# A change to a kernel

A Trainium2 kernel in Tile for eight cores. Each change is traced through the code before it is run; then its result is given, and at the end why.

## The reference

~~~python
import numpy as np
import jax
import jax.numpy as jnp
def _softmax(x, axis=-1):
    return jax.nn.softmax(x, axis=axis)
def _gelu(x):
    return jax.nn.gelu(x, approximate=True)
def _silu(x):
    return jax.nn.silu(x)
def _sigmoid(x):
    return jax.nn.sigmoid(x)
def _layernorm(x, axis=-1, eps=1e-05):
    m = jnp.mean(x, axis=axis, keepdims=True)
    v = jnp.var(x, axis=axis, keepdims=True)
    return (x - m) / jnp.sqrt(v + eps)
def _scatter_add(tgt, idx, src, axis=0):
    return tgt.at[idx].add(src)
def _segment_sum(src, seg, n):
    return jax.ops.segment_sum(src, seg, n)
kernel_name = 'mk_adj_preln_d2_adj_r2_79a6ce'
def setup_float32(seed: int=0):
    np.random.seed(seed)
    _w = jnp.asarray
    def _rec_inputs():
        import jax
        import jax.numpy as jnp
        _gk = jax.random.key(0)
        x = -0.000929 + 1 * jax.random.normal(jax.random.fold_in(_gk, 1), (4096, 128), jnp.float32)
        _w = (1.0 + jnp.arange(4096, dtype=jnp.float32)) ** (-0.5)
        _w = _w / _w.mean()
        _pij = jnp.clip(0.000488281 * _w[:, None] * _w[None, :], 0.0, 1.0)
        _a = jax.random.uniform(jax.random.fold_in(_gk, 2), (4096, 4096)) < _pij
        _af = _a.astype(jnp.float32)
        adj = _af
        return (x, adj)
    x, adj = _rec_inputs()
    def _L0_gnn_setup():
        import jax, jax.numpy as jnp
        import numpy as np
        N_BLOCKS = 16
        BLOCK = 256
        N = N_BLOCKS * BLOCK
        E = 128
        LAYER_NUM = 2
        NEG = -9000000000000000.0
        def _build_adj():
            filter_num = [BLOCK] * N_BLOCKS
            adj = np.zeros((N, N), dtype=np.float32)
            row = last = filter_num[0]
            for num in filter_num:
                adj[row:row + num, row - last:row] = 1.0
                row += num
                last = num
            np.fill_diagonal(adj, 0.0)
            return adj
        def _gat_layer(h, adj, W, b):
            n, e = h.shape
            att = jnp.matmul(h, h.T) / jnp.sqrt(jnp.asarray(e, h.dtype))
            A = jnp.where(adj > 0, att, jnp.asarray(NEG, h.dtype))
            A = jax.nn.softmax(A, axis=1)
            d = jnp.arange(n)
            A = A * 0.5
            A = A.at[d, d].add(0.5)
            nf1 = jnp.sum(adj[:, 0] != 0)
            mask = d < nf1
            A = jnp.where(mask[:, None], 0.0, A)
            A = A.at[d, d].set(jnp.where(mask, 1.0, A[d, d]))
            h_new = jnp.matmul(h, W.T) + b
            return jax.nn.relu(jnp.matmul(A, h_new))
        key = jax.random.key(0)
        k_h, k_w0, k_w1 = jax.random.split(key, 3)
        h = jax.random.normal(k_h, (N, E), dtype=jnp.float32)
        adj = jnp.asarray(_build_adj())
        s = 1.0 / np.sqrt(E)
        W0 = jax.random.normal(k_w0, (E, E), dtype=jnp.float32) * s
        b0 = jnp.zeros((E,), dtype=jnp.float32)
        W1 = jax.random.normal(k_w1, (E, E), dtype=jnp.float32) * s
        b1 = jnp.zeros((E,), dtype=jnp.float32)
        return {'h': h, 'adj': adj, 'W0': W0, 'b0': b0, 'W1': W1, 'b1': b1}
    _L0_gnn_all = _L0_gnn_setup()
    _L0_gnn_in = {k: v for k, v in _L0_gnn_all.items() if k in ('W0', 'b0', 'W1', 'b1')}
    del _L0_gnn_all
    def _L1_gnn_setup():
        import jax, jax.numpy as jnp
        import numpy as np
        N = 4096
        D_IN = 128
        D_OUT = 128
        key = jax.random.key(0)
        k1, k2, k3, k4 = jax.random.split(key, 4)
        x = jax.random.normal(k1, (N, D_IN), dtype=jnp.float32)
        adj = jax.random.uniform(k2, (N, N), dtype=jnp.float32)
        W = jax.random.normal(k3, (D_OUT, D_IN), dtype=jnp.float32) * (1.0 / np.sqrt(D_IN))
        b = jax.random.normal(k4, (D_OUT,), dtype=jnp.float32) * 0.01
        return {'x': x, 'adj': adj, 'W': W, 'b': b}
    _L1_gnn_all = _L1_gnn_setup()
    _L1_gnn_in = {k: v for k, v in _L1_gnn_all.items() if k in ('W', 'b')}
    del _L1_gnn_all
    return {'x': x, 'adj': adj, 'L0_gnn_W0': _L0_gnn_in['W0'], 'L0_gnn_b0': _L0_gnn_in['b0'], 'L0_gnn_W1': _L0_gnn_in['W1'], 'L0_gnn_b1': _L0_gnn_in['b1'], 'L1_gnn_W': _L1_gnn_in['W'], 'L1_gnn_b': _L1_gnn_in['b']}
def reference_float32(x, adj, L0_gnn_W0, L0_gnn_b0, L0_gnn_W1, L0_gnn_b1, L1_gnn_W, L1_gnn_b):
    import jax
    import jax.numpy as jnp
    def _L0_gnn_ref(h, adj, W0, b0, W1, b1):
        import jax, jax.numpy as jnp
        import numpy as np
        N_BLOCKS = 16
        BLOCK = 256
        N = N_BLOCKS * BLOCK
        E = 128
        LAYER_NUM = 2
        NEG = -9000000000000000.0
        def _build_adj():
            filter_num = [BLOCK] * N_BLOCKS
            adj = np.zeros((N, N), dtype=np.float32)
            row = last = filter_num[0]
            for num in filter_num:
                adj[row:row + num, row - last:row] = 1.0
                row += num
                last = num
            np.fill_diagonal(adj, 0.0)
            return adj
        def _gat_layer(h, adj, W, b):
            n, e = h.shape
            att = jnp.matmul(h, h.T) / jnp.sqrt(jnp.asarray(e, h.dtype))
            A = jnp.where(adj > 0, att, jnp.asarray(NEG, h.dtype))
            A = jax.nn.softmax(A, axis=1)
            d = jnp.arange(n)
            A = A * 0.5
            A = A.at[d, d].add(0.5)
            nf1 = jnp.sum(adj[:, 0] != 0)
            mask = d < nf1
            A = jnp.where(mask[:, None], 0.0, A)
            A = A.at[d, d].set(jnp.where(mask, 1.0, A[d, d]))
            h_new = jnp.matmul(h, W.T) + b
            return jax.nn.relu(jnp.matmul(A, h_new))
        x = _gat_layer(h, adj, W0, b0)
        x = _gat_layer(x, adj, W1, b1)
        return x
    def _L1_gnn_ref(x, adj, W, b):
        import jax, jax.numpy as jnp
        import numpy as np
        N = 4096
        D_IN = 128
        D_OUT = 128
        a_hat = adj + jnp.eye(adj.shape[0], dtype=adj.dtype)
        d_inv_sqrt = jnp.sum(a_hat, axis=1) ** (-0.5)
        a_norm = a_hat * d_inv_sqrt[:, None] * d_inv_sqrt[None, :]
        out = a_norm @ x
        out = out @ W.T + b
        return out
    h = jnp.maximum(_layernorm(x, axis=-1), 0.0)
    x = x + _L0_gnn_ref(h, adj, L0_gnn_W0, L0_gnn_b0, L0_gnn_W1, L0_gnn_b1)
    h = jnp.maximum(_layernorm(x, axis=-1), 0.0)
    x = x + _L1_gnn_ref(h, adj, L1_gnn_W, L1_gnn_b)
    return x
_drawn_inputs = setup_float32
def setup_float32(seed=0):
    import zlib
    import numpy as np
    out = dict(_drawn_inputs(seed))
    spreads = {'L0_gnn_b0': (0.0, 0.1), 'L0_gnn_b1': (0.0, 0.1)}
    factors = {'L1_gnn_b': 6.759}
    for name, (base, spread) in spreads.items():
        noise = np.random.default_rng([zlib.crc32(name.encode()), seed]).standard_normal(out[name].shape)
        drawn = base * np.exp(spread * noise) if base else spread * noise
        out[name] = jnp.asarray(drawn.astype(out[name].dtype))
    for name, factor in factors.items():
        out[name] = (out[name] * factor).astype(out[name].dtype)
    return out
def setup_inputs():
    return {k: jnp.asarray(v).astype(jnp.bfloat16) for k, v in setup_float32(0).items()}
def reference(**inputs):
    out = reference_float32(**{k: v.astype(jnp.float32) for k, v in inputs.items()})
    return jax.tree.map(lambda v: v.astype(jnp.bfloat16), out)
~~~

## The kernel

This version passes the check below.

~~~python
import concourse.bass as bass
from concourse import mybir
from concourse.masks import make_identity
BF = mybir.dt.bfloat16
F32 = mybir.dt.float32
ALU = mybir.AluOpType
ACTF = mybir.ActivationFunctionType
GROUPS = [list(range(8))]
N, E, P, R, T = 4096, 128, 128, 8, 4
OWN = N // R
W1 = 130
SCALE = 1.0 / float(E) ** 0.5
EPS = 1e-5
def input_shard_spec():
    row = ("core_a", "core_b", "hbm")
    return {"x": (row, None), "adj": (row, None)}
def allgather(tc, dst, src):
    with tc.collective(replica_groups=GROUPS, shared_outs=[dst], sems=1) as cc:
        inc = cc.remote_dma_broadcast_einops(dst, src, remote_sem=cc.sems[0], repeat="R p f -> S p R f")
        cc.wait_inc(cc.sems[0], inc, acquire=[dst])
def kernel(tc, ins, outs):
    nc = tc.nc
    x, adj, out = ins["x"], ins["adj"], outs[0]
    V, S, PE, G = nc.vector, nc.scalar, nc.tensor, nc.gpsimd
    with (
        tc.tile_pool(name="sb", bufs=1) as sb,
        tc.tile_pool(name="wk", bufs=3) as wk,
        tc.tile_pool(name="pa", bufs=2, space=bass.MemoryType.PSUM) as pa,
        tc.tile_pool(name="pt", bufs=2, space=bass.MemoryType.PSUM) as pt,
        tc.tile_pool(name="pg", bufs=1, space=bass.MemoryType.PSUM) as pg,
    ):
        x_sb = sb.tile([P, T, E], BF, name="x_sb")
        nc.sync.dma_start(out=x_sb[:], in_=x[:, :].rearrange("(t p) e -> p t e", p=P))
        wn = sb.tile([P, 3, E], BF, name="wn")
        bB = sb.tile([P, 3, E], BF, name="bB")
        bT = sb.tile([P, 3, 1], BF, name="bT")
        for k, (wk_, bk_) in enumerate((("L0_gnn_W0", "L0_gnn_b0"), ("L0_gnn_W1", "L0_gnn_b1"), ("L1_gnn_W", "L1_gnn_b"))):
            nc.scalar.dma_start(out=wn[:, k, :], in_=ins[wk_][:, :])
            nc.scalar.dma_start(out=bB[:, k, :], in_=ins[bk_][:].unsqueeze(0).to_broadcast([P, E]))
            nc.scalar.dma_start(out=bT[:, k, :], in_=ins[bk_][:].unsqueeze(1))
        adjn = [sb.tile([P, T, 1024], BF, name=f"adjn{q}") for q in range(4)]
        for q in range(4):
            nc.sync.dma_start(out=adjn[q][:], in_=adj[:, q * 1024:(q + 1) * 1024].rearrange("(t p) j -> p t j", p=P))
        ident = sb.tile([P, P], BF, name="ident")
        make_identity(nc, ident[:])
        ones = sb.tile([P, P], BF, name="ones")
        G.memset(ones[:], 1.0)
        ones32 = sb.tile([P, P], F32, name="ones32")
        G.memset(ones32[:], 1.0)
        iota_i = sb.tile([P, T], F32, name="iota_i")
        G.iota(iota_i[:], pattern=[[P, T]], base=0, channel_multiplier=1, allow_small_or_imprecise_dtypes=True)
        CW = OWN + T * W1
        comb = [sb.tile([P, CW], BF, name=f"comb{l}") for l in range(2)]
        call = [sb.tile([P, R, CW], BF, name=f"call{l}") for l in range(2)]
        hT = [c[:, 0:OWN] for c in comb]
        ha = [c[:, OWN:CW] for c in comb]
        hTall = [c[:, :, 0:OWN] for c in call]
        haall = [c[:, :, OWN:CW] for c in call]
        hs = sb.tile([P, T * E], BF, name="hs")
        hsall = sb.tile([P, R, T * E], BF, name="hsall")
        for l in range(2):
            v = ha[l].rearrange("p (t w) -> p t w", w=W1)
            G.memset(v[:, :, E:W1], 1.0)
        WT = sb.tile([P, 3, E], BF, name="WT")
        pw = pt.tile([P, 512], BF, name="tp")
        for k in range(3):
            PE.transpose(pw[:, k * E:(k + 1) * E], wn[:, k, :], ident[:])
        S.copy(WT[:].rearrange("p k e -> p (k e)"), pw[:, 0:3 * E])
        eps = sb.tile([P, 1], F32, name="eps")
        G.memset(eps[:], EPS)
        def rsqrt(dst, src, bias):
            lnv = wk.tile([P, T], F32, name="lnv")
            S.activation(lnv[:], src, ACTF.Ln, bias=bias)
            S.activation(dst, lnv[:], ACTF.Exp, scale=-0.5)
        def layernorm_relu(src, dst_fn, post=None):
            mv = wk.tile([P, T, 2], F32, name="mv")
            for t in range(T):
                st = wk.tile([P, 6], F32, name="st")
                V.bn_stats(st[:], src(t))
                V.bn_aggr(mv[:, t, :], st[:])
            rs = wk.tile([P, T], F32, name="rs")
            rsqrt(rs[:], mv[:, :, 1], eps[:])
            if post is not None:
                V.tensor_tensor(rs[:], rs[:], post, op=ALU.mult)
            for t in range(T):
                xc = wk.tile([P, E], F32, name="xc")
                V.tensor_scalar(xc[:], src(t), mv[:, t, 0:1], rs[:, t:t + 1], op0=ALU.subtract, op1=ALU.mult)
                V.tensor_scalar(dst_fn(t), xc[:], 0.0, None, op0=ALU.max)
        hav = [h.rearrange("p (t w) -> p t w", w=W1) for h in ha]
        layernorm_relu(lambda t: x_sb[:, t, :], lambda t: hav[0][:, t, 0:E])
        ph = pt.tile([P, 512], BF, name="tp")
        for t in range(T):
            PE.transpose(ph[:, t * P:(t + 1) * P], hav[0][:, t, 0:E], ident[:])
        V.tensor_copy(hT[0], ph[:])
        allgather(tc, call[0][:], comb[0][:])
        adjT = [sb.tile([P, OWN], BF, name=f"adjT{c}") for c in range(32)]
        mskT = [sb.tile([P, OWN], BF, name=f"mskT{c}") for c in range(32)]
        for c in range(32):
            q, o = divmod(c, 8)
            ps = pt.tile([P, 512], BF, name="tp")
            for t in range(T):
                PE.transpose(ps[:, t * P:(t + 1) * P], adjn[q][:, t, o * P:(o + 1) * P], ident[:])
            V.tensor_copy(adjT[c][:], ps[:])
            V.tensor_scalar(mskT[c][:], adjT[c][:], 0.0, None, op0=ALU.is_gt)
        degq = sb.tile([P, T, 4], F32, name="degq")
        for q in range(4):
            for t in range(T):
                junk = wk.tile([P, 1024], BF, name="junk")
                V.tensor_scalar(junk[:], adjn[q][:, t, :], 1.0, 0.0, op0=ALU.mult, op1=ALU.add, accum_out=degq[:, t, q:q + 1])
        deg = sb.tile([P, T], F32, name="deg")
        V.tensor_reduce(deg[:], degq[:], axis=mybir.AxisListType.X, op=ALU.add)
        dis = sb.tile([P, T], F32, name="dis")
        rsqrt(dis[:], deg[:], ones32[:, 0:1])
        nz = sb.tile([P, T], F32, name="nz")
        nzs = sb.tile([P, 1], F32, name="nzs")
        V.tensor_scalar(nz[:], adjn[0][:, :, 0], 0.0, None, op0=ALU.not_equal)
        V.tensor_reduce(nzs[:], nz[:], axis=mybir.AxisListType.X, op=ALU.add)
        nzall = sb.tile([P, R, 1], F32, name="nzall")
        allgather(tc, nzall[:], nzs[:])
        nzsum = sb.tile([P, 1], F32, name="nzsum")
        V.tensor_reduce(nzsum[:], nzall[:].rearrange("p r o -> p (r o)"), axis=mybir.AxisListType.X, op=ALU.add)
        pn = pt.tile([P, 512], F32, name="tp")
        PE.matmul(pn[:, 0:1], lhsT=ones32[:], rhs=nzsum[:], start=True, stop=True)
        gi = sb.tile([P, T], F32, name="gi")
        pid = nc.vector.partition_id()
        pidf = sb.tile([P, 1], F32, name="pidf")
        nf = sb.tile([P, 1], F32, name="nf")
        V.tensor_copy(nf[:], pn[:, 0:1])
        rk = nc.inline_tensor(__import__("numpy").repeat(__import__("numpy").arange(8, dtype="float32")[:, None] * 512.0, 128, 1), name="rkoff")
        pids = nc.sync.partition_id()
        nc.sync.dma_start(out=pidf[:], in_=rk[bass.ds(pids, 1), :].rearrange("o p -> p o"))
        V.tensor_scalar(gi[:], iota_i[:], pidf[:], nf[:], op0=ALU.add, op1=ALU.is_ge)
        alpha = sb.tile([P, T], F32, name="alpha")
        oma = sb.tile([P, T], F32, name="oma")
        V.tensor_scalar(alpha[:], gi[:], 0.5, None, op0=ALU.mult)
        V.tensor_scalar(oma[:], gi[:], -0.5, 1.0, op0=ALU.mult, op1=ALU.add)
        def gat(l):
            hb = sb.tile([P, T, E], F32, name=f"hb{l}")
            for t in range(T):
                V.tensor_scalar(hb[:, t, :], hav[l][:, t, 0:E], oma[:, t:t + 1], None, op0=ALU.mult)
            agg = [pg.tile([P, 512], F32, name=f"agg{i}") for i in range(2)]
            hv = haall[l].rearrange("p r (t w) -> p r t w", w=W1)
            pS = pt.tile([P, 512], F32, name="tp")
            for c in range(32):
                PE.matmul(pS[:, 0:E + 1], lhsT=ones[:], rhs=hv[:, c // T, c % T, 0:E + 1], start=(c == 0), stop=(c == 31))
            Ssb = sb.tile([P, E + 1], F32, name=f"Ssb{l}")
            V.tensor_copy(Ssb[:], pS[:, 0:E + 1])
            for g in range(16):
                ps = pa.tile([P, 1024], F32, name="att")
                for k in range(2):
                    c = 2 * g + k
                    PE.matmul(ps[:, k * 512:(k + 1) * 512], lhsT=hTall[l][:, c // T, (c % T) * P:(c % T + 1) * P], rhs=hT[l], start=True, stop=True)
                ex = wk.tile([P, 1024], BF, name="ex")
                S.activation(ex[:], ps[:], ACTF.Exp, scale=SCALE)
                em = wk.tile([P, 1024], BF, name="em")
                for k in range(2):
                    c = 2 * g + k
                    V.tensor_tensor(em[:, k * 512:(k + 1) * 512], ex[:, k * 512:(k + 1) * 512], mskT[c][:], op=ALU.mult)
                for k in range(2):
                    c = 2 * g + k
                    for t in range(T):
                        PE.matmul(agg[t // 2][:, (t % 2) * 256:(t % 2) * 256 + E + 1], lhsT=em[:, k * 512 + t * P:k * 512 + (t + 1) * P], rhs=hv[:, c // T, c % T, 0:E + 1], start=(c == 0 and t % 2 == 0), stop=(c == 31), skip_group_check=True)
            pv = pt.tile([P, 512], BF, name="tp")
            vT = sb.tile([P, OWN], BF, name=f"vT{l}")
            for t in range(T):
                a = agg[t // 2][:, (t % 2) * 256:(t % 2) * 256 + E + 1]
                z = wk.tile([P, 1], F32, name="z")
                V.tensor_scalar(z[:], a[:, E:E + 1], 0.0, None, op0=ALU.is_equal)
                U = wk.tile([P, E + 1], F32, name="U")
                V.scalar_tensor_tensor(U[:], Ssb[:], z[:], a, op0=ALU.mult, op1=ALU.add)
                ra = wk.tile([P, 1], F32, name="ra")
                V.reciprocal(ra[:], U[:, E:E + 1])
                V.tensor_tensor(ra[:], ra[:], alpha[:, t:t + 1], op=ALU.mult)
                vv = wk.tile([P, E], BF, name="vv")
                V.scalar_tensor_tensor(vv[:], U[:, 0:E], ra[:], hb[:, t, :], op0=ALU.mult, op1=ALU.add)
                PE.transpose(pv[:, t * P:(t + 1) * P], vv[:], ident[:])
            S.copy(vT[:], pv[:])
            return vT
        for l in range(2):
            vT = gat(l)
            pn_ = pa.tile([P, 1024], F32, name="att")
            for t in range(T):
                PE.matmul(pn_[:, t * E:(t + 1) * E], lhsT=vT[:, t * P:(t + 1) * P], rhs=WT[:, l, :], start=(t == 0), stop=True, skip_group_check=True)
            bb = bB[:, l, :].unsqueeze(1).to_broadcast([P, T, E])
            hsum = wk.tile([P, T, E], F32, name="hsum")
            V.tensor_tensor(hsum[:], pn_[:, 0:512].rearrange("p (t e) -> p t e", t=T), bb, op=ALU.add)
            if l == 0:
                pT = pa.tile([P, 1024], F32, name="att")
                PE.matmul(pT[:, 0:512], lhsT=WT[:, l, :], rhs=vT[:], start=True, stop=True)
                S.activation(hT[1], pT[:, 0:512], ACTF.Relu, bias=bT[:, l, :])
                V.tensor_scalar(hav[1][:, :, 0:E], hsum[:], 0.0, None, op0=ALU.max)
                allgather(tc, call[1][:], comb[1][:])
            else:
                x1 = sb.tile([P, T, E], F32, name="x1")
                V.scalar_tensor_tensor(x1[:].rearrange("p t e -> p (t e)"), hsum[:].rearrange("p t e -> p (t e)"), 0.0, x_sb[:].rearrange("p t e -> p (t e)"), op0=ALU.max, op1=ALU.add)
                layernorm_relu(lambda t: x1[:, t, :], lambda t: hs[:, t * E:(t + 1) * E], post=dis[:])
        allgather(tc, hsall[:], hs[:])
        x1b = sb.tile([P, T, E], F32, name="x1b")
        V.tensor_tensor(x1b[:], x1[:], bB[:, 2, :].unsqueeze(1).to_broadcast([P, T, E]), op=ALU.add)
        go = pa.tile([P, 1024], F32, name="att")
        for c in range(32):
            PE.matmul(go[:, 0:512], lhsT=hsall[:, c // T, (c % T) * P:(c % T + 1) * P], rhs=adjT[c][:], start=(c == 0), stop=False, skip_group_check=True)
        for t in range(T):
            PE.matmul(go[:, t * P:(t + 1) * P], lhsT=hs[:, t * E:(t + 1) * E], rhs=ident[:], start=False, stop=True, skip_group_check=True)
        gT = sb.tile([P, OWN], BF, name="gT")
        S.copy(gT[:], go[:, 0:512])
        fo = pa.tile([P, 1024], F32, name="att")
        res = sb.tile([P, OWN], BF, name="res")
        for t in range(T):
            PE.matmul(fo[:, t * E:(t + 1) * E], lhsT=gT[:, t * P:(t + 1) * P], rhs=WT[:, 2, :], start=(t == 0), stop=True, skip_group_check=True)
        for t in range(T):
            V.scalar_tensor_tensor(res[:, t * E:(t + 1) * E], fo[:, t * E:(t + 1) * E], dis[:, t:t + 1], x1b[:, t, :], op0=ALU.mult, op1=ALU.add)
        resall = sb.tile([P, R, OWN], BF, name="resall")
        allgather(tc, resall[:], res[:])
        nc.sync.dma_start(out=out[:, :].rearrange("(r t p) e -> p r t e", p=P, t=T), in_=resall[:].rearrange("p r (t e) -> p r t e", t=T))
~~~

## The check

Each version is built for the chip and then run in the instruction-level simulator with its race detector on. The run must end, and the outputs must be finite and agree with the reference within bounds. A version can fail by a data race, a semaphore race, a deadlock, NaN or inf, wrong values, a read of memory that it has not written, or a refusal by the build. The simulator fills memory that was never written with NaN and refuses most reads of bytes that still belong to an earlier tile. Tile gives a tile its slot at its first write; tiles of one tag take their slots in the order in which the code first writes them, while other ready work may be reordered; a deadlock over slots is found when the kernel is built.

## Change 1, to the kernel above

~~~diff
--- before.py
+++ after.py
@@ -1,3 +1,4 @@
+import numpy as np
 import concourse.bass as bass
 from concourse import mybir
 from concourse.masks import make_identity
@@ -5,10 +6,14 @@
 F32 = mybir.dt.float32
 ALU = mybir.AluOpType
 ACTF = mybir.ActivationFunctionType
+AX = mybir.AxisListType.X
 GROUPS = [list(range(8))]
 N, E, P, R, T = 4096, 128, 128, 8, 4
 OWN = N // R
 W1 = 130
+HO = 256
+SO = HO + 2 * W1
+PW = SO + 4
 SCALE = 1.0 / float(E) ** 0.5
 EPS = 1e-5
 def input_shard_spec():
@@ -30,186 +35,253 @@
         tc.tile_pool(name="pg", bufs=1, space=bass.MemoryType.PSUM) as pg,
     ):
         x_sb = sb.tile([P, T, E], BF, name="x_sb")
-        nc.sync.dma_start(out=x_sb[:], in_=x[:, :].rearrange("(t p) e -> p t e", p=P))
-        wn = sb.tile([P, 3, E], BF, name="wn")
-        bB = sb.tile([P, 3, E], BF, name="bB")
-        bT = sb.tile([P, 3, 1], BF, name="bT")
-        for k, (wk_, bk_) in enumerate((("L0_gnn_W0", "L0_gnn_b0"), ("L0_gnn_W1", "L0_gnn_b1"), ("L1_gnn_W", "L1_gnn_b"))):
-            nc.scalar.dma_start(out=wn[:, k, :], in_=ins[wk_][:, :])
-            nc.scalar.dma_start(out=bB[:, k, :], in_=ins[bk_][:].unsqueeze(0).to_broadcast([P, E]))
-            nc.scalar.dma_start(out=bT[:, k, :], in_=ins[bk_][:].unsqueeze(1))
+        nc.sync.dma_start(out=x_sb[:], in_=x[:, :].rearrange("(p t) e -> p t e", t=T))
         adjn = [sb.tile([P, T, 1024], BF, name=f"adjn{q}") for q in range(4)]
-        for q in range(4):
-            nc.sync.dma_start(out=adjn[q][:], in_=adj[:, q * 1024:(q + 1) * 1024].rearrange("(t p) j -> p t j", p=P))
+        def load_adj(q):
+            return nc.sync.dma_start(out=adjn[q][:], in_=adj[:, q * 1024:(q + 1) * 1024].rearrange("(p t) j -> p t j", t=T))
+        load_adj(0)
+        load_adj(1)
         ident = sb.tile([P, P], BF, name="ident")
         make_identity(nc, ident[:])
         ones = sb.tile([P, P], BF, name="ones")
         G.memset(ones[:], 1.0)
         ones32 = sb.tile([P, P], F32, name="ones32")
         G.memset(ones32[:], 1.0)
+        mhalf = sb.tile([P, T], F32, name="mhalf")
+        G.memset(mhalf[:], -0.5)
+        comb = [[sb.tile([P, PW], BF, name=f"comb{l}{h}") for h in range(2)] for l in range(2)]
+        call = [[sb.tile([P, R, PW], BF, name=f"call{l}{h}") for h in range(2)] for l in range(2)]
+        for l in range(2):
+            for h in range(2):
+                G.memset(comb[l][h][:, HO:PW], 1.0)
+        def own_ha(l, t):
+            return comb[l][t // 2][:, HO + (t % 2) * W1:HO + (t % 2) * W1 + E]
+        hs = [sb.tile([P, 2 * E], BF, name=f"hs{h}") for h in range(2)]
+        hsall = [sb.tile([P, R, 2 * E], BF, name=f"hsall{h}") for h in range(2)]
+        def ln_half(src, h, dst, post=None):
+            mv = wk.tile([P, 2, 2], F32, name="mv")
+            for k in range(2):
+                st = wk.tile([P, 6], F32, name="st")
+                V.bn_stats(st[:], src(2 * h + k))
+                V.bn_aggr(mv[:, k, :], st[:])
+            rs = wk.tile([P, 2], F32, name="rs")
+            V.tensor_scalar(rs[:], mv[:, :, 1], EPS, None, op0=ALU.add)
+            G.tensor_tensor(rs[:], rs[:], mhalf[:, 0:2], op=ALU.pow)
+            if post is not None:
+                G.tensor_tensor(rs[:], rs[:], post, op=ALU.mult)
+            for k in range(2):
+                u = wk.tile([P, E], F32, name="u")
+                V.tensor_scalar(u[:], src(2 * h + k), mv[:, k, 0:1], 0.0, op0=ALU.subtract, op1=ALU.max)
+                S.activation(dst(2 * h + k), u[:], ACTF.Copy, scale=rs[:, k:k + 1])
+        nz = sb.tile([P, T], F32, name="nz")
+        nzs = sb.tile([P, 1], F32, name="nzs")
+        V.tensor_scalar(nz[:], adjn[0][:, :, 0], 0.0, None, op0=ALU.not_equal)
+        V.tensor_reduce(nzs[:], nz[:], axis=AX, op=ALU.add)
+        last = None
+        for h in range(2):
+            ln_half(lambda t: x_sb[:, t, :], h, lambda t: own_ha(0, t))
+            ph = pt.tile([P, 1024], BF, name="tp")
+            for k in range(2):
+                PE.transpose(ph[:, k * P:(k + 1) * P], own_ha(0, 2 * h + k), ident[:])
+            sacc = wk.tile([P, 1], F32, name="sacc")
+            last = S.activation(comb[0][h][:, 0:HO], ph[:, 0:HO], ACTF.Copy, accum_out=sacc[:])
+            G.tensor_copy(comb[0][h][:, SO:SO + 1], sacc[:])
+            G.tensor_tensor(comb[0][h][:, SO + 1:SO + 2], sacc[:], comb[0][h][:, SO:SO + 1], op=ALU.subtract)
+            if h == 1:
+                V.tensor_copy(comb[0][h][:, SO + 2:SO + 3], nzs[:])
+            allgather(tc, call[0][h][:], comb[0][h][:])
+        for q in (2, 3):
+            d = load_adj(q)
+            tc.add_manual_dep(d.ins, last.ins.name, mybir.DependencyInfo(mybir.DependencyClass.Sync, mybir.DependencyReason.DATA), reason="exchange first")
+        wn = sb.tile([P, 3, E], BF, name="wn")
+        brow = sb.tile([1, 3, E], BF, name="brow")
+        for k, (wk_, bk_) in enumerate((("L0_gnn_W0", "L0_gnn_b0"), ("L0_gnn_W1", "L0_gnn_b1"), ("L1_gnn_W", "L1_gnn_b"))):
+            nc.gpsimd.dma_start(out=wn[:, k, :], in_=ins[wk_][:, :])
+            nc.gpsimd.dma_start(out=brow[:, k, :], in_=ins[bk_][:].unsqueeze(0))
+        rk = nc.inline_tensor(np.repeat(np.arange(8, dtype=np.float32)[:, None] * OWN, P, 1), name="rkoff")
+        pidf = sb.tile([P, 1], F32, name="pidf")
+        pid = nc.gpsimd.partition_id()
+        nc.gpsimd.dma_start(out=pidf[:], in_=rk[bass.ds(pid, 1), :].rearrange("o p -> p o"))
         iota_i = sb.tile([P, T], F32, name="iota_i")
-        G.iota(iota_i[:], pattern=[[P, T]], base=0, channel_multiplier=1, allow_small_or_imprecise_dtypes=True)
-        CW = OWN + T * W1
-        comb = [sb.tile([P, CW], BF, name=f"comb{l}") for l in range(2)]
-        call = [sb.tile([P, R, CW], BF, name=f"call{l}") for l in range(2)]
-        hT = [c[:, 0:OWN] for c in comb]
-        ha = [c[:, OWN:CW] for c in comb]
-        hTall = [c[:, :, 0:OWN] for c in call]
-        haall = [c[:, :, OWN:CW] for c in call]
-        hs = sb.tile([P, T * E], BF, name="hs")
-        hsall = sb.tile([P, R, T * E], BF, name="hsall")
-        for l in range(2):
-            v = ha[l].rearrange("p (t w) -> p t w", w=W1)
-            G.memset(v[:, :, E:W1], 1.0)
+        G.iota(iota_i[:], pattern=[[1, T]], base=0, channel_multiplier=T, allow_small_or_imprecise_dtypes=True)
         WT = sb.tile([P, 3, E], BF, name="WT")
-        pw = pt.tile([P, 512], BF, name="tp")
+        pw = pt.tile([P, 1024], BF, name="tp")
         for k in range(3):
             PE.transpose(pw[:, k * E:(k + 1) * E], wn[:, k, :], ident[:])
         S.copy(WT[:].rearrange("p k e -> p (k e)"), pw[:, 0:3 * E])
-        eps = sb.tile([P, 1], F32, name="eps")
-        G.memset(eps[:], EPS)
-        def rsqrt(dst, src, bias):
-            lnv = wk.tile([P, T], F32, name="lnv")
-            S.activation(lnv[:], src, ACTF.Ln, bias=bias)
-            S.activation(dst, lnv[:], ACTF.Exp, scale=-0.5)
-        def layernorm_relu(src, dst_fn, post=None):
-            mv = wk.tile([P, T, 2], F32, name="mv")
-            for t in range(T):
-                st = wk.tile([P, 6], F32, name="st")
-                V.bn_stats(st[:], src(t))
-                V.bn_aggr(mv[:, t, :], st[:])
-            rs = wk.tile([P, T], F32, name="rs")
-            rsqrt(rs[:], mv[:, :, 1], eps[:])
-            if post is not None:
-                V.tensor_tensor(rs[:], rs[:], post, op=ALU.mult)
-            for t in range(T):
-                xc = wk.tile([P, E], F32, name="xc")
-                V.tensor_scalar(xc[:], src(t), mv[:, t, 0:1], rs[:, t:t + 1], op0=ALU.subtract, op1=ALU.mult)
-                V.tensor_scalar(dst_fn(t), xc[:], 0.0, None, op0=ALU.max)
-        hav = [h.rearrange("p (t w) -> p t w", w=W1) for h in ha]
-        layernorm_relu(lambda t: x_sb[:, t, :], lambda t: hav[0][:, t, 0:E])
-        ph = pt.tile([P, 512], BF, name="tp")
+        bT = sb.tile([P, 3], F32, name="bT")
+        pb = pt.tile([P, 512], F32, name="tp")
+        for k in range(3):
+            PE.matmul(pb[:, k:k + 1], lhsT=brow[0:1, k, :], rhs=ones[0:1, 0:1], start=True, stop=True, skip_group_check=True)
+        V.tensor_copy(bT[:], pb[:, 0:3])
+        adjT = [sb.tile([P, 2, T, OWN], BF, name=f"adjT{q}") for q in range(4)]
+        mskT = [sb.tile([P, 2, T, OWN], BF, name=f"mskT{q}") for q in range(4)]
+        for q in range(4):
+            for r2 in range(2):
+                for tp in range(2):
+                    ps = pt.tile([P, 1024], BF, name="tp")
+                    for t2 in range(2):
+                        for t in range(T):
+                            src = adjn[q][:, t, :].rearrange("p (r c s) -> p r s c", r=2, s=T)[:, r2, 2 * tp + t2, :]
+                            PE.transpose(ps[:, t2 * 512 + t * P:t2 * 512 + (t + 1) * P], src, ident[:])
+                    o = adjT[q][:, r2, 2 * tp:2 * tp + 2, :].rearrange("p t i -> p (t i)")
+                    if q < 2:
+                        S.copy(o, ps[:])
+                    else:
+                        V.tensor_copy(o, ps[:])
+                    V.tensor_scalar(mskT[q][:, r2, 2 * tp:2 * tp + 2, :].rearrange("p t i -> p (t i)"), o, 0.0, None, op0=ALU.is_gt)
+        nzsum = sb.tile([P, 1], F32, name="nzsum")
+        V.tensor_reduce(nzsum[:], call[0][1][:, :, SO + 2], axis=AX, op=ALU.add)
+        pn = pt.tile([P, 512], F32, name="tp")
+        PE.matmul(pn[:, 0:1], lhsT=ones32[:], rhs=nzsum[:], start=True, stop=True)
+        nf = sb.tile([P, 1], F32, name="nf")
+        V.tensor_copy(nf[:], pn[:, 0:1])
+        gi = sb.tile([P, T], F32, name="gi")
+        V.tensor_scalar(gi[:], iota_i[:], pidf[:], nf[:], op0=ALU.add, op1=ALU.is_ge)
+        alpha = sb.tile([P, T], F32, name="alpha")
+        oma = sb.tile([P, T], F32, name="oma")
+        V.tensor_scalar(alpha[:], gi[:], 0.5, None, op0=ALU.mult)
+        V.tensor_scalar(oma[:], gi[:], -0.5, 1.0, op0=ALU.mult, op1=ALU.add)
+        dOma = sb.tile([P, T, P], BF, name="dOma")
         for t in range(T):
-            PE.transpose(ph[:, t * P:(t + 1) * P], hav[0][:, t, 0:E], ident[:])
-        V.tensor_copy(hT[0], ph[:])
-        allgather(tc, call[0][:], comb[0][:])
-        adjT = [sb.tile([P, OWN], BF, name=f"adjT{c}") for c in range(32)]
-        mskT = [sb.tile([P, OWN], BF, name=f"mskT{c}") for c in range(32)]
-        for c in range(32):
-            q, o = divmod(c, 8)
-            ps = pt.tile([P, 512], BF, name="tp")
-            for t in range(T):
-                PE.transpose(ps[:, t * P:(t + 1) * P], adjn[q][:, t, o * P:(o + 1) * P], ident[:])
-            V.tensor_copy(adjT[c][:], ps[:])
-            V.tensor_scalar(mskT[c][:], adjT[c][:], 0.0, None, op0=ALU.is_gt)
+            V.tensor_scalar(dOma[:, t, :], ident[:], oma[:, t:t + 1], None, op0=ALU.mult)
+        zz = sb.tile([P, T], F32, name="zz")
+        z4 = sb.tile([P, T], F32, name="z4")
+        Sbc = [sb.tile([P, E], F32, name=f"Sbc{l}") for l in range(2)]
+        agg = [None, None]
+        def column_sums(l):
+            s8 = wk.tile([P, 2], F32, name="s8")
+            for h in range(2):
+                V.tensor_reduce(s8[:, h:h + 1], call[l][h][:, :, SO:SO + 2], axis=mybir.AxisListType.XY, op=ALU.add)
+            st_ = wk.tile([P, 1], F32, name="st_")
+            V.tensor_tensor(st_[:], s8[:, 0:1], s8[:, 1:2], op=ALU.add)
+            dS = wk.tile([P, P], F32, name="dS")
+            V.tensor_scalar(dS[:], ident[:], st_[:], None, op0=ALU.mult)
+            pS = pt.tile([P, 512], F32, name="tp")
+            PE.matmul(pS[:, 0:P], lhsT=ones32[:], rhs=dS[:], start=True, stop=True)
+            V.tensor_copy(Sbc[l][:], pS[:, 0:P])
+        def group(l, ih, chunks, msk, first, final):
+            ps = pa.tile([P, 1024], F32, name="att")
+            for k, (r, tj) in enumerate(chunks):
+                PE.matmul(ps[:, k * 256:(k + 1) * 256], lhsT=call[l][tj // 2][:, r, (tj % 2) * P:(tj % 2 + 1) * P], rhs=comb[l][ih][:, 0:HO], start=True, stop=True, skip_group_check=True)
+            ex = wk.tile([P, 1024], BF, name="ex")
+            S.activation(ex[:], ps[:], ACTF.Exp, scale=SCALE)
+            em = wk.tile([P, 1024], BF, name="em")
+            if len(msk.shape) == 4:
+                ev = [v[:].rearrange("p (a b i) -> p a b i", a=2, b=2) for v in (em, ex)]
+            else:
+                ev = [v[:].rearrange("p (a i) -> p a i", a=4) for v in (em, ex)]
+            V.tensor_tensor(ev[0], ev[1], msk, op=ALU.mult)
+            for k, (r, tj) in enumerate(chunks):
+                rhs = call[l][tj // 2][:, r, HO + (tj % 2) * W1:HO + (tj % 2) * W1 + E + 1]
+                for t2 in range(2):
+                    PE.matmul(agg[ih][:, t2 * 256:t2 * 256 + E + 1], lhsT=em[:, k * 256 + t2 * P:k * 256 + (t2 + 1) * P], rhs=rhs, start=(first and k == 0 and t2 == 0), stop=(final and k == 3), skip_group_check=True)
+        def group_rank(l, ih, r, first, final):
+            q, r2 = divmod(r, 2)
+            group(l, ih, [(r, t) for t in range(T)], mskT[q][:, r2, :, ih * 256:(ih + 1) * 256], first, final)
+        def group_pair(l, ih, q, jh, first, final):
+            group(l, ih, [(2 * q + r2, 2 * jh + k) for r2 in range(2) for k in range(2)], mskT[q][:, :, 2 * jh:2 * jh + 2, ih * 256:(ih + 1) * 256], first, final)
+        x1 = sb.tile([P, T, E], F32, name="x1")
+        x1b = sb.tile([P, T, E], F32, name="x1b")
+        dis = sb.tile([P, T], F32, name="dis")
+        def chain(l, h):
+            a = agg[h]
+            sv = a[:].rearrange("p (t w) -> p t w", w=256)[:, :, E]
+            hsl = slice(2 * h, 2 * h + 2)
+            if l == 0:
+                V.tensor_scalar(zz[:, hsl], sv, 0.0, None, op0=ALU.is_equal)
+                V.tensor_scalar(z4[:, hsl], sv, 0.0, float(N), op0=ALU.is_equal, op1=ALU.mult)
+            ra = wk.tile([P, 2], F32, name="ra")
+            V.tensor_tensor(ra[:], z4[:, hsl], sv, op=ALU.add)
+            V.reciprocal(ra[:], ra[:])
+            V.tensor_tensor(ra[:], ra[:], alpha[:, hsl], op=ALU.mult)
+            pv = pt.tile([P, 512], F32, name="tp")
+            for k in range(2):
+                t = 2 * h + k
+                U = wk.tile([P, E], F32, name="U")
+                V.scalar_tensor_tensor(U[:], Sbc[l][:], zz[:, t:t + 1], a[:, k * 256:k * 256 + E], op0=ALU.mult, op1=ALU.add)
+                vv = wk.tile([P, E], BF, name="vv")
+                S.activation(vv[:], U[:], ACTF.Copy, scale=ra[:, k:k + 1])
+                PE.matmul(pv[:, k * P:(k + 1) * P], lhsT=own_ha(l, t), rhs=dOma[:, t, :], start=(k == 0), stop=False, skip_group_check=True)
+                PE.matmul(pv[:, k * P:(k + 1) * P], lhsT=vv[:], rhs=ident[:], start=False, stop=True, skip_group_check=True)
+            vT = wk.tile([P, 256], BF, name="vT")
+            V.tensor_copy(vT[:], pv[:, 0:256])
+            po = pt.tile([P, 512], F32, name="tp")
+            if l == 0:
+                PE.matmul(po[:, 0:256], lhsT=WT[:, l, :], rhs=vT[:], start=True, stop=True, skip_group_check=True)
+            for k in range(2):
+                o = po[:, 256 + k * E:256 + (k + 1) * E]
+                PE.matmul(o, lhsT=ones[0:1, :], rhs=brow[0:1, l, :], start=True, stop=False, skip_group_check=True)
+                PE.matmul(o, lhsT=vT[:, k * P:(k + 1) * P], rhs=WT[:, l, :], start=False, stop=True, skip_group_check=True)
+            if l == 0:
+                sacc = wk.tile([P, 1], F32, name="sacc")
+                S.activation(comb[1][h][:, 0:HO], po[:, 0:256], ACTF.Relu, bias=bT[:, l:l + 1], accum_out=sacc[:])
+                G.tensor_copy(comb[1][h][:, SO:SO + 1], sacc[:])
+                G.tensor_tensor(comb[1][h][:, SO + 1:SO + 2], sacc[:], comb[1][h][:, SO:SO + 1], op=ALU.subtract)
+                V.tensor_scalar(comb[1][h][:, HO:SO].rearrange("p (t w) -> p t w", w=W1)[:, :, 0:E], po[:, 256:512].rearrange("p (t w) -> p t w", w=E), 0.0, None, op0=ALU.max)
+                allgather(tc, call[1][h][:], comb[1][h][:])
+            else:
+                V.scalar_tensor_tensor(x1[:, hsl, :].rearrange("p t e -> p (t e)"), po[:, 256:512], 0.0, x_sb[:, hsl, :].rearrange("p t e -> p (t e)"), op0=ALU.max, op1=ALU.add)
+                ln_half(lambda t: x1[:, t, :], h, lambda t: hs[h][:, (t % 2) * E:(t % 2 + 1) * E], post=dis[:, hsl])
+                allgather(tc, hsall[h][:], hs[h][:])
+        column_sums(0)
+        agg[0] = pg.tile([P, 512], F32, name="aggA")
+        agg[1] = pg.tile([P, 512], F32, name="aggB")
+        for r in range(4):
+            for ih in range(2):
+                group_rank(0, ih, r, r == 0, False)
+        for ih in range(2):
+            for r in range(4, 8):
+                group_rank(0, ih, r, False, r == 7)
+            chain(0, ih)
         degq = sb.tile([P, T, 4], F32, name="degq")
         for q in range(4):
             for t in range(T):
                 junk = wk.tile([P, 1024], BF, name="junk")
                 V.tensor_scalar(junk[:], adjn[q][:, t, :], 1.0, 0.0, op0=ALU.mult, op1=ALU.add, accum_out=degq[:, t, q:q + 1])
         deg = sb.tile([P, T], F32, name="deg")
-        V.tensor_reduce(deg[:], degq[:], axis=mybir.AxisListType.X, op=ALU.add)
-        dis = sb.tile([P, T], F32, name="dis")
-        rsqrt(dis[:], deg[:], ones32[:, 0:1])
-        nz = sb.tile([P, T], F32, name="nz")
-        nzs = sb.tile([P, 1], F32, name="nzs")
-        V.tensor_scalar(nz[:], adjn[0][:, :, 0], 0.0, None, op0=ALU.not_equal)
-        V.tensor_reduce(nzs[:], nz[:], axis=mybir.AxisListType.X, op=ALU.add)
-        nzall = sb.tile([P, R, 1], F32, name="nzall")
-        allgather(tc, nzall[:], nzs[:])
-        nzsum = sb.tile([P, 1], F32, name="nzsum")
-        V.tensor_reduce(nzsum[:], nzall[:].rearrange("p r o -> p (r o)"), axis=mybir.AxisListType.X, op=ALU.add)
-        pn = pt.tile([P, 512], F32, name="tp")
-        PE.matmul(pn[:, 0:1], lhsT=ones32[:], rhs=nzsum[:], start=True, stop=True)
-        gi = sb.tile([P, T], F32, name="gi")
-        pid = nc.vector.partition_id()
-        pidf = sb.tile([P, 1], F32, name="pidf")
-        nf = sb.tile([P, 1], F32, name="nf")
-        V.tensor_copy(nf[:], pn[:, 0:1])
-        rk = nc.inline_tensor(__import__("numpy").repeat(__import__("numpy").arange(8, dtype="float32")[:, None] * 512.0, 128, 1), name="rkoff")
-        pids = nc.sync.partition_id()
-        nc.sync.dma_start(out=pidf[:], in_=rk[bass.ds(pids, 1), :].rearrange("o p -> p o"))
-        V.tensor_scalar(gi[:], iota_i[:], pidf[:], nf[:], op0=ALU.add, op1=ALU.is_ge)
-        alpha = sb.tile([P, T], F32, name="alpha")
-        oma = sb.tile([P, T], F32, name="oma")
-        V.tensor_scalar(alpha[:], gi[:], 0.5, None, op0=ALU.mult)
-        V.tensor_scalar(oma[:], gi[:], -0.5, 1.0, op0=ALU.mult, op1=ALU.add)
-        def gat(l):
-            hb = sb.tile([P, T, E], F32, name=f"hb{l}")
-            for t in range(T):
-                V.tensor_scalar(hb[:, t, :], hav[l][:, t, 0:E], oma[:, t:t + 1], None, op0=ALU.mult)
-            agg = [pg.tile([P, 512], F32, name=f"agg{i}") for i in range(2)]
-            hv = haall[l].rearrange("p r (t w) -> p r t w", w=W1)
-            pS = pt.tile([P, 512], F32, name="tp")
-            for c in range(32):
-                PE.matmul(pS[:, 0:E + 1], lhsT=ones[:], rhs=hv[:, c // T, c % T, 0:E + 1], start=(c == 0), stop=(c == 31))
-            Ssb = sb.tile([P, E + 1], F32, name=f"Ssb{l}")
-            V.tensor_copy(Ssb[:], pS[:, 0:E + 1])
-            for g in range(16):
-                ps = pa.tile([P, 1024], F32, name="att")
+        V.tensor_reduce(deg[:], degq[:], axis=AX, op=ALU.add)
+        V.tensor_scalar(deg[:], deg[:], 1.0, None, op0=ALU.add)
+        G.tensor_tensor(dis[:], deg[:], mhalf[:], op=ALU.pow)
+        agg[0] = pg.tile([P, 512], F32, name="aggA")
+        agg[1] = pg.tile([P, 512], F32, name="aggB")
+        for ih in range(2):
+            for q in range(4):
+                group_pair(1, ih, q, 0, q == 0, False)
+        column_sums(1)
+        for ih in range(2):
+            for q in range(4):
+                group_pair(1, ih, q, 1, False, q == 3)
+            chain(1, ih)
+        bB = sb.tile([P, E], F32, name="bB")
+        pbb = pt.tile([P, 512], F32, name="tp")
+        PE.matmul(pbb[:, 0:E], lhsT=ones[0:1, :], rhs=brow[0:1, 2, :], start=True, stop=True)
+        V.tensor_copy(bB[:], pbb[:, 0:E])
+        G.tensor_tensor(x1b[:], x1[:], bB[:].unsqueeze(1).to_broadcast([P, T, E]), op=ALU.add)
+        go = [pg.tile([P, 512], F32, name="aggA"), pg.tile([P, 512], F32, name="aggB")]
+        res = [sb.tile([P, 2 * E], BF, name=f"res{h}") for h in range(2)]
+        resall = [sb.tile([P, R, 2 * E], BF, name=f"resall{h}") for h in range(2)]
+        ov = out[:, :].rearrange("(r p t) e -> p r t e", p=P, t=T)
+        def gcn(ih, jh, first):
+            for k in range(2):
+                t = 2 * ih + k
+                if ih == jh:
+                    PE.matmul(go[ih][:, k * P:(k + 1) * P], lhsT=hs[ih][:, k * E:(k + 1) * E], rhs=ident[:], start=(first and k == 0), stop=False, skip_group_check=True)
+            for r in range(R):
                 for k in range(2):
-                    c = 2 * g + k
-                    PE.matmul(ps[:, k * 512:(k + 1) * 512], lhsT=hTall[l][:, c // T, (c % T) * P:(c % T + 1) * P], rhs=hT[l], start=True, stop=True)
-                ex = wk.tile([P, 1024], BF, name="ex")
-                S.activation(ex[:], ps[:], ACTF.Exp, scale=SCALE)
-                em = wk.tile([P, 1024], BF, name="em")
-                for k in range(2):
-                    c = 2 * g + k
-                    V.tensor_tensor(em[:, k * 512:(k + 1) * 512], ex[:, k * 512:(k + 1) * 512], mskT[c][:], op=ALU.mult)
-                for k in range(2):
-                    c = 2 * g + k
-                    for t in range(T):
-                        PE.matmul(agg[t // 2][:, (t % 2) * 256:(t % 2) * 256 + E + 1], lhsT=em[:, k * 512 + t * P:k * 512 + (t + 1) * P], rhs=hv[:, c // T, c % T, 0:E + 1], start=(c == 0 and t % 2 == 0), stop=(c == 31), skip_group_check=True)
-            pv = pt.tile([P, 512], BF, name="tp")
-            vT = sb.tile([P, OWN], BF, name=f"vT{l}")
-            for t in range(T):
-                a = agg[t // 2][:, (t % 2) * 256:(t % 2) * 256 + E + 1]
-                z = wk.tile([P, 1], F32, name="z")
-                V.tensor_scalar(z[:], a[:, E:E + 1], 0.0, None, op0=ALU.is_equal)
-                U = wk.tile([P, E + 1], F32, name="U")
-                V.scalar_tensor_tensor(U[:], Ssb[:], z[:], a, op0=ALU.mult, op1=ALU.add)
-                ra = wk.tile([P, 1], F32, name="ra")
-                V.reciprocal(ra[:], U[:, E:E + 1])
-                V.tensor_tensor(ra[:], ra[:], alpha[:, t:t + 1], op=ALU.mult)
-                vv = wk.tile([P, E], BF, name="vv")
-                V.scalar_tensor_tensor(vv[:], U[:, 0:E], ra[:], hb[:, t, :], op0=ALU.mult, op1=ALU.add)
-                PE.transpose(pv[:, t * P:(t + 1) * P], vv[:], ident[:])
-            S.copy(vT[:], pv[:])
-            return vT
-        for l in range(2):
-            vT = gat(l)
-            pn_ = pa.tile([P, 1024], F32, name="att")
-            for t in range(T):
-                PE.matmul(pn_[:, t * E:(t + 1) * E], lhsT=vT[:, t * P:(t + 1) * P], rhs=WT[:, l, :], start=(t == 0), stop=True, skip_group_check=True)
-            bb = bB[:, l, :].unsqueeze(1).to_broadcast([P, T, E])
-            hsum = wk.tile([P, T, E], F32, name="hsum")
-            V.tensor_tensor(hsum[:], pn_[:, 0:512].rearrange("p (t e) -> p t e", t=T), bb, op=ALU.add)
-            if l == 0:
-                pT = pa.tile([P, 1024], F32, name="att")
-                PE.matmul(pT[:, 0:512], lhsT=WT[:, l, :], rhs=vT[:], start=True, stop=True)
-                S.activation(hT[1], pT[:, 0:512], ACTF.Relu, bias=bT[:, l, :])
-                V.tensor_scalar(hav[1][:, :, 0:E], hsum[:], 0.0, None, op0=ALU.max)
-                allgather(tc, call[1][:], comb[1][:])
-            else:
-                x1 = sb.tile([P, T, E], F32, name="x1")
-                V.scalar_tensor_tensor(x1[:].rearrange("p t e -> p (t e)"), hsum[:].rearrange("p t e -> p (t e)"), 0.0, x_sb[:].rearrange("p t e -> p (t e)"), op0=ALU.max, op1=ALU.add)
-                layernorm_relu(lambda t: x1[:, t, :], lambda t: hs[:, t * E:(t + 1) * E], post=dis[:])
-        allgather(tc, hsall[:], hs[:])
-        x1b = sb.tile([P, T, E], F32, name="x1b")
-        V.tensor_tensor(x1b[:], x1[:], bB[:, 2, :].unsqueeze(1).to_broadcast([P, T, E]), op=ALU.add)
-        go = pa.tile([P, 1024], F32, name="att")
-        for c in range(32):
-            PE.matmul(go[:, 0:512], lhsT=hsall[:, c // T, (c % T) * P:(c % T + 1) * P], rhs=adjT[c][:], start=(c == 0), stop=False, skip_group_check=True)
-        for t in range(T):
-            PE.matmul(go[:, t * P:(t + 1) * P], lhsT=hs[:, t * E:(t + 1) * E], rhs=ident[:], start=False, stop=True, skip_group_check=True)
-        gT = sb.tile([P, OWN], BF, name="gT")
-        S.copy(gT[:], go[:, 0:512])
-        fo = pa.tile([P, 1024], F32, name="att")
-        res = sb.tile([P, OWN], BF, name="res")
-        for t in range(T):
-            PE.matmul(fo[:, t * E:(t + 1) * E], lhsT=gT[:, t * P:(t + 1) * P], rhs=WT[:, 2, :], start=(t == 0), stop=True, skip_group_check=True)
-        for t in range(T):
-            V.scalar_tensor_tensor(res[:, t * E:(t + 1) * E], fo[:, t * E:(t + 1) * E], dis[:, t:t + 1], x1b[:, t, :], op0=ALU.mult, op1=ALU.add)
-        resall = sb.tile([P, R, OWN], BF, name="resall")
-        allgather(tc, resall[:], res[:])
-        nc.sync.dma_start(out=out[:, :].rearrange("(r t p) e -> p r t e", p=P, t=T), in_=resall[:].rearrange("p r (t e) -> p r t e", t=T))
+                    q, r2 = divmod(r, 2)
+                    PE.matmul(go[ih][:, 0:256], lhsT=hsall[jh][:, r, k * E:(k + 1) * E], rhs=adjT[q][:, r2, 2 * jh + k, ih * 256:(ih + 1) * 256], start=(first and ih != jh and r == 0 and k == 0), stop=(r == 7 and k == 1), skip_group_check=True)
+        gcn(0, 0, True)
+        gcn(1, 0, True)
+        for ih in range(2):
+            gcn(ih, 1, False)
+            gT = wk.tile([P, 256], BF, name="vT")
+            S.copy(gT[:], go[ih][:, 0:256])
+            fo = pt.tile([P, 512], F32, name="tp")
+            for k in range(2):
+                PE.matmul(fo[:, k * E:(k + 1) * E], lhsT=gT[:, k * P:(k + 1) * P], rhs=WT[:, 2, :], start=True, stop=True, skip_group_check=True)
+            for k in range(2):
+                t = 2 * ih + k
+                V.scalar_tensor_tensor(res[ih][:, k * E:(k + 1) * E], fo[:, k * E:(k + 1) * E], dis[:, t:t + 1], x1b[:, t, :], op0=ALU.mult, op1=ALU.add)
+            allgather(tc, resall[ih][:], res[ih][:])
+            nc.sync.dma_start(out=ov[:, :, 2 * ih:2 * ih + 2, :], in_=resall[ih][:].rearrange("p r (t e) -> p r t e", t=2))
~~~

### Trace

1. Hunks in order.
   - Constants: `HO=256`, `SO=516`, `PW=520`, `AX`.
   - Loads: rows of `x` and `adj` go to `(p t)`; `load_adj(0)` and `load_adj(1)` are early, 2 and 3 later with `add_manual_dep`.
   - `comb`/`call` split by halves; columns SO to SO+3 carry sums and a count.
   - `ln_half` uses a GpSimd `pow` and a ScalarE `Copy` with a pointer scale.
   - Biases come through `brow` and K=1 matmuls.
   - `adjT`/`mskT` become four tiles of `[P,2,T,OWN]`.
   - `column_sums`, `group`, `chain` and `gcn` replace `gat` and the tail. Tags: `tp`, `att`, `aggA`, `aggB`, and several in `wk`.

2. PSUM space. `att` is `[P,1024]` F32, 2 banks × 2 bufs = 4. `tp` is 2 KiB either as BF 1024 or F32 512, so 2 banks. `aggA` and `aggB` take 1 each. The sum is 8, exactly the banks available. SBUF: `adjn`, `adjT`, `mskT` 98304; `call` 33280; `hsall` and `resall` 16384; `comb` 4160; about 13 KiB of others; `wk` about 8.5 KiB × 3. This is near 190 KB, well under 208 KiB.

3. Does the row permutation hold together? `adjn[q][p,t,j]` is own row 4p+t. For q=0, r2=0, tp=0, t2=1, t=2, `rearrange("p (r c s) -> p r s c")[:, 0, 1, :]` picks columns 4c+1. The transpose lands in `ps[c, 512+256+p]`, which becomes `adjT[0][c, 0, 1, 256+p]`. `call[l][tj // 2][:, r, (tj % 2)*P...]` holds node 4c+tj of rank r, and `comb[l][ih]` holds own t=2ih+k. The last trip (q=3, r2=1, s=3) covers rank 7, columns 3584+4c+3. `iota` with `[[1,T]]` and multiplier T gives 4p+t, and `out` uses `(r p t)`. All agree.

4. Are all sent bytes written? `G.memset(comb[l][h][:, HO:PW], 1.0)` covers 256 to 519, and the ScalarE activation writes 0:256. `own_ha` overwrites 128 of each 130. SO and SO+1 get the sum's high and low parts. SO+2 gets `nzs` only for h=1, and only `call[0][1]` is read there. Per-partition counts are at most 4, exact in bf16.

5. `column_sums`: the XY reduction of `call[l][h][:, :, SO:SO + 2]` adds 8×2 values per feature. `dS` is diagonal, and a ones matmul spreads sum f to column f on every partition. With zero denominator, `z4` gives 4096 and `U` gives `Sbc`, the uniform softmax mean. Layer 1 reuses `zz`, which depends only on the mask.

6. `group`. Rank form: mask `[P,4,256]` against em `(a i)`, a=4. Pair form: `[P,2,2,256]`, chunks with r2 outer and k inner, matching `a b`. Three free dims fit the three step pairs of a 3-D pattern. The `att` matmuls write two 256-column pieces per bank with `start=True`; the second clears only the bits, and the Trainium skill's PSUM page says data stays. No piece accumulates, so nothing is lost.

7. `agg[ih]`: first group k=0, t2=0 has start; t2=1 at column 256 finds bits cleared and overwrites, later ones add. In layer 0, r=0 starts each bank, r=7 ends it. In layer 1, q=0 jh=0 starts, q=3 jh=1 ends. The new `aggA` and `go` tiles must wait for the prior tile's reads in `chain`, which never wait on the later tile. No slot cycle.

8. `po`. Could the second `start=True` spoil the first half? Sequence: `po[:,0:256]` complete; bias k=0 start; vT k=0 adds; bias k=1 start; vT k=1 adds. Clearing at k=1 comes after k=0 has finished adding, so data survives. Bias k=1 is ready before `vT`; hoisting it would turn the k=0 add into an overwrite. The accesses share one tile and bank, and same-bank TensorE pairs get queue order, so program order stands. This rests on that ordering rather than on data overlap.

9. `pv`: k=0 starts, k=1 has start False on cleared columns. `own_ha.T @ dOma` plus `vv.T @ ident` yields the transposed mixture. Rows of A sum to 1, so adding the bias after is right.

10. `gcn`: go[0] starts at the identity k=0, k=1 overwrites cleared columns. go[1] starts at r=0, k=0 of `gcn(1,0)` over all 256 columns; its identity matmuls come later with start False on the same bytes, so a WAW edge holds them. `a_hat` times `dis` on both sides is complete through `hs` and the last `scalar_tensor_tensor`.

11. Operand legality. GpSimd compute touches only SBUF, `rs`, `sacc`, `comb`, `dis` and `x1b` among it. VectorE takes at most one PSUM tensor: `a` with `Sbc`, `sv` with `z4`, `po` with `x_sb`, `fo` with `x1b`. ScalarE `Copy` takes scale as a pointer and an accumulator, as the ScalarE page allows for activations. relu before the positive scale equals relu after it. Whether GpSimd accepts `ALU.pow` the Trainium skill does not say; arguments are var+eps and deg+1, positive.

12. Does the manual edge cycle? `load_adj(2)` and `load_adj(3)` are tied to `last`, the h=1 `comb[0]` activation, which needs only `x_sb`, `ident` and `ph`. The edge makes the loads wait on work that does not need them. The `tp` tiles up to the first `pS`, in order (two `ph`, `pw`, `pb`, sixteen `ps`, `pn`, `pS`), each drain without a later one. The `nz` read needs `adjn[0]`, loaded early.

13. `dis` is written before `chain(1, ·)` reads it; `x1` is complete before `x1b`. Each collective has its own destination, with `acquire=[dst]`, and no `call` buffer is reused.

14. Forecast: indices, flags and writers close. Riskiest access is the second `start=True` in `po`, closed by the same-bank queue order. Residual doubt lies with `pow` on GpSimd and the `Sync` manual edge, where no printed line shows a refusal. A pass is expected.

Verdict before the run: it passes the check (chance of passing: 77 in 100).

### Result

The version passed the check.

## Why change 1 passed

A near version produced NaN or inf:

~~~text
concourse.bass_interp.WorkerFailure: Worker process crashed during simulation: 4 (exit code 1), 8 (exit code 1)
Worker 4 raised bass_rust.NonfiniteError: comb00_128 has 1 nan elements, 0.0015024038461538462%
(The other workers' errors are in this exception's `raised`, and on stderr.)
~~~

From that version to this one:

~~~diff
--- before.py
+++ after.py
@@ -86,5 +86,6 @@
             sacc = wk.tile([P, 1], F32, name="sacc")
             last = S.activation(comb[0][h][:, 0:HO], ph[:, 0:HO], ACTF.Copy, accum_out=sacc[:])
-            G.tensor_copy(comb[0][h][:, SO:SO + 2].bitcast(F32), sacc[:])
+            G.tensor_copy(comb[0][h][:, SO:SO + 1], sacc[:])
+            G.tensor_tensor(comb[0][h][:, SO + 1:SO + 2], sacc[:], comb[0][h][:, SO:SO + 1], op=ALU.subtract)
             if h == 1:
                 V.tensor_copy(comb[0][h][:, SO + 2:SO + 3], nzs[:])
@@ -152,5 +153,5 @@
             s8 = wk.tile([P, 2], F32, name="s8")
             for h in range(2):
-                V.tensor_reduce(s8[:, h:h + 1], call[l][h][:, :, SO:SO + 2].bitcast(F32).rearrange("p r o -> p (r o)"), axis=AX, op=ALU.add)
+                V.tensor_reduce(s8[:, h:h + 1], call[l][h][:, :, SO:SO + 2], axis=mybir.AxisListType.XY, op=ALU.add)
             st_ = wk.tile([P, 1], F32, name="st_")
             V.tensor_tensor(st_[:], s8[:, 0:1], s8[:, 1:2], op=ALU.add)
@@ -216,5 +217,6 @@
                 sacc = wk.tile([P, 1], F32, name="sacc")
                 S.activation(comb[1][h][:, 0:HO], po[:, 0:256], ACTF.Relu, bias=bT[:, l:l + 1], accum_out=sacc[:])
-                G.tensor_copy(comb[1][h][:, SO:SO + 2].bitcast(F32), sacc[:])
+                G.tensor_copy(comb[1][h][:, SO:SO + 1], sacc[:])
+                G.tensor_tensor(comb[1][h][:, SO + 1:SO + 2], sacc[:], comb[1][h][:, SO:SO + 1], op=ALU.subtract)
                 V.tensor_scalar(comb[1][h][:, HO:SO].rearrange("p (t w) -> p t w", w=W1)[:, :, 0:E], po[:, 256:512].rearrange("p (t w) -> p t w", w=E), 0.0, None, op0=ALU.max)
                 allgather(tc, call[1][h][:], comb[1][h][:])
~~~

The easiest place to break was the column-sum payload in `comb`. The near version wrote `comb[0][h][:, SO:SO + 2].bitcast(F32)`, placing one fp32 sum across two BF elements of a BF tile. Read as bf16, the low 16 bits of an fp32 are arbitrary, and if bits 14 to 7 of that half are all ones with a nonzero remainder they spell NaN. The message reports "1 nan elements, 0.0015024038461538462%" in `comb00_128`. A `[P, PW]` tile has 128 × 520 = 66560 elements, and 1/66560 is exactly that percentage. So one bf16 element tripped the check. The repair changes only how the sum is stored and read and keeps `sacc` as it was, and the run then passes, so that element was the low half of a finite `sacc`. The message does not name the column.

The passing version writes a real bf16 value to `SO`, then the remainder `sacc - comb[..SO]` to `SO + 1`. Both are finite when `sacc` is. `column_sums` adds both parts over ranks with `AxisListType.XY`, into F32, so about 16 of an fp32 sum's 24 significant bits survive. The same pair replaces the bitcast for `comb[1]`.

The deciding rule fits the message: bytes of a tile that are read as bf16, as `allgather` reads `comb[0][h][:]`, are judged as bf16. The near version's fp32 reader would have recovered the same bits, so harm on a chip is doubtful; not run.

The trace in hindsight. Step 4 came nearest: "SO and SO+1 get the sum's high and low parts". It named the deciding columns and what they hold, but not that each part must be a finite bf16. Step 14 instead ranked the second `start=True` in `po` as riskiest, which the near run does not test.

Step 12 is false in "needs only `x_sb`, `ident` and `ph`": the path to `last` also passes through `mhalf`, which the `pow` in `ln_half` reads. The conclusion of no cycle stands. Step 1 is loose in "columns SO to SO+3 carry sums and a count": `SO + 3` only keeps the 1.0 of the memset, and so does `SO + 2` except in `comb[0][1]`.

The recounts hold: 8 PSUM banks, 98304, 33280, 16384 and 4160 bytes, column 3584, sixteen `ps` tiles.

In this check, the pass settles the doubts of step 11 on GpSimd `pow` and step 12 on the manual edge. Step 8 rested on queue order; this run did not break it.

To carry over. When a change packs fp32 bits into a bf16 tile through a bitcast and the tile is then read or sent as bf16, check whether each 16-bit half can spell NaN or inf. A high part plus a remainder, each a genuine bf16 value, avoids that.
